# A change to a kernel

A Trainium2 kernel in raw Bass. Each change is traced through the code before it is run; then its result is given, and at the end why.

## The inputs

The reference program's inputs, by name, type and shape:

~~~text
x: float32 [16, 512, 256]
ctx_1024: float32 [16, 64, 256]
mask_SxS2_bk1: bool [512, 64]
L0_xattn_Wq: float32 [256, 256]
L0_xattn_Wk: float32 [256, 256]
L0_xattn_Wv: float32 [256, 256]
L0_xattn_wq_h: float32 [256, 16]
L0_xattn_bq_h: float32 [16]
L0_xattn_wk_h: float32 [256, 16]
L0_xattn_bk_h: float32 [16]
L0_xattn_wv_h: float32 [256, 16]
L0_xattn_bv_h: float32 [16]
L0_xattn_Wo: float32 [256, 256]
L0_ffn_w1: float32 [1024, 256]
L0_ffn_b1: float32 [1024]
L0_ffn_w2: float32 [256, 1024]
L0_ffn_b2: float32 [256]
~~~

## The kernel

This version passes the check below. Parts that the changes do not touch are left out, as marked.

~~~python
from contextlib import ExitStack
import concourse.bass as bass
from concourse import mybir
ALU = mybir.AluOpType
ACT = mybir.ActivationFunctionType
AX = mybir.AxisListType
F32 = mybir.dt.float32
F16 = mybir.dt.float16
BF16 = mybir.dt.bfloat16
U32 = mybir.dt.uint32
U8 = mybir.dt.uint8
P = 128
EPS = 1e-5
MASKED = -1000000000.0
X_SCALE = 2048.0
H_TOP = 2.0 ** 14
E_SCALE = 2.0 ** 15
MV_TOP = 2.0 ** 10
LEAST_BOUND = 1e-20
def xattn_ffn_kernel(nc, x, ctx_in, mask, Wq, Wk, Wv, wq_h, bq_h, wk_h, bk_h, wv_h, bv_h, Wo,
                     w1, b1, w2, b2, out):
    B, S, D = x.shape
    SK = ctx_in.shape[1]
    HD = wq_h.shape[1]
    H = w1.shape[0]
    T = S // P
    KD = D // P
    C = H // P
    KT = B * SK // P
    HALF = 512
    NH = B * SK // HALF
    SCORE_SCALE = float(HD) ** -0.5
    V_AT = 32
    POOL_HI = (1, 5, 6, 7)
    ACT_HI = (0, 2, 3, 4)
    TAIL = 2
    assert S == 512 and D == 256 and SK == 64 and HD == 16 and C == 8 and B % 2 == 0 and NH == 2
    x_v = x.rearrange("b (p j) d -> b p j d", p=P)
    out_v = out.rearrange("b (p j) d -> b p j d", p=P)
    with ExitStack() as stack:
        def sb(name, shape, dt=F32):
            return stack.enter_context(nc.sbuf_tensor(name, shape, dt))
        def sem(name):
            return stack.enter_context(nc.semaphore(name))
        ident = sb("ident", [P, P])
        ident16 = sb("ident16", [P, P], F16)
        ones = sb("ones", [P, P])
        sel = sb("sel", [P, V_AT + HD])
        wq_sb = sb("wq_sb", [P, KD, D])
        wk_sb = sb("wk_sb", [P, KD, D])
        wv_sb = sb("wv_sb", [P, KD, D])
        wo_sb = sb("wo_sb", [P, KD, D])
        wqT = sb("wqT", [P, KD, D])
        wkT = sb("wkT", [P, KD, D])
        wvT = sb("wvT", [P, KD, D])
# ... lines 56 to 78 left out
        neg1 = sb("neg1", [P, C * D], F16)
        neg2 = sb("neg2", [P, KD * H], F16)
        sgn1 = sb("sgn1", [P, C * D], F16)
# ... lines 82 to 94 left out
        inv_pow2 = sb("inv_pow2", [P, 1])
        h_scale = sb("h_scale", [P, 1])
        h_unscale = sb("h_unscale", [P, 1])
        abs2 = sb("abs2", [P, KD])
# ... lines 99 to 111 left out
        st = [sb(f"st{n}", [P, T, 2]) for n in range(2)]
        nmean = [sb(f"nmean{n}", [P, T]) for n in range(2)]
        vare = [sb(f"vare{n}", [P, T]) for n in range(2)]
        rstd = [sb(f"rstd{n}", [P, T]) for n in range(2)]
        nmr = [sb(f"nmr{n}", [P, T]) for n in range(2)]
        xh = [sb(f"xh{n}", [P, T, D]) for n in range(2)]
        xT_hi = sb("xT_hi", [P, KD, S], F16)
        xT_lo = sb("xT_lo", [P, KD, S], F16)
        sc = sb("sc", [P, T, SK])
        nmax = sb("nmax", [P, T])
        e_sb = sb("e_sb", [P, T, SK])
        e_hl = sb("e_hl", [P, T, 2, SK], F16)
        esum = sb("esum", [P, T])
        esum_scaled = sb("esum_scaled", [P, T])
        einv = sb("einv", [P, T])
        eT = sb("eT", [P, T, P], F16)
        x1 = sb("x1", [P, T, D])
        x1b = [sb(f"x1b{n}", [P, T, D]) for n in range(2)]
        x_hi = [sb(f"x_hi{n}", [P, KD, S], F16) for n in range(2)]
        x_lo = [sb(f"x_lo{n}", [P, KD, S], F16) for n in range(2)]
        h_sb = [sb(f"h_sb{n}", [P, S]) for n in range(4)]
        h_hi = [sb(f"h_hi{n}", [P, S], F16) for n in range(4)]
        h_lo = [sb(f"h_lo{n}", [P, S], F16) for n in range(4)]
        z_sb = [sb(f"z_sb{n}", [P, T, D]) for n in range(2)]
        psY = [stack.enter_context(nc.psum_tensor(f"psY{n}", [P, 512], F32)) for n in range(4)]
        psZ = [stack.enter_context(nc.psum_tensor(f"psZ{n}", [P, 512], F32)) for n in range(2)]
        psW = [stack.enter_context(nc.psum_tensor(f"psW{n}", [P, 512], F32)) for n in range(2)]
        loaded = {n: sem("ld_" + n) for n in
                  ("wq", "wk", "wv", "wo", "kq_heads", "v_head", "biases", "ctx", "mask", "w1", "w2", "b1", "b2")}
        consts = sem("consts")
        identity = sem("identity")
        gaps_zeroed = sem("gaps_zeroed")
        sel_ready = sem("sel_ready")
        bq_ready = sem("bq_ready")
        bias_abs_ready = sem("bias_abs_ready")
        kv_maxed = sem("kv_maxed")
        mags_ready = sem("mags_ready")
        mags_reduced = sem("mags_reduced")
        mv_steps = sem("mv_steps")
        mv_scales_ready = sem("mv_scales_ready")
        M_hi_copied = sem("M_hi_copied")
# ... lines 153 to 179 left out
        sgn1_ready = sem("sgn1_ready")
# ... lines 181 to 186 left out
        alpha1_ready = sem("alpha1_ready")
        scales_ready = sem("scales_ready")
        diag2_ready = sem("diag2_ready")
        alpha2_ready = sem("alpha2_ready")
# ... lines 191 to 196 left out
        x_turned = sem("x_turned")
        xT_hi_copied = sem("xT_hi_copied")
        xT_copied = sem("xT_copied")
        scored = sem("scored")
        sc_steps = sem("sc_steps")
        sc_maxed = sem("sc_maxed")
        exped = sem("exped")
        e_hi_done = sem("e_hi_done")
        e_split = sem("e_split")
        esum_used = sem("esum_used")
        einv_ready = sem("einv_ready")
        e_turned = sem("e_turned")
        eT_copied = sem("eT_copied")
        attended = sem("attended")
        x1_ready = sem("x1_ready")
        x1_turned = sem("x1_turned")
        hi_copied = sem("hi_copied")
        lo_copied = sem("lo_copied")
        y_ready = sem("y_ready")
        gelu_done = sem("gelu_done")
        hi_by_act = sem("hi_by_act")
        hi_by_pool = sem("hi_by_pool")
        h_lo_done = sem("h_lo_done")
        z_added = sem("z_added")
        z_scaled = sem("z_scaled")
        x1b_ready = sem("x1b_ready")
        out_ready = sem("out_ready")
        out_half_ready = sem("out_half_ready")
        wait_carrier = sem("wait_carrier")
        block = stack.enter_context(nc.Block())
        def val(i, par, per, n):
            return i * (2 * per) + (per * par + n)
        def dma_val(i, par):
            return i * 16 + 16 * (par // 2 + 1)
        def wait(eng, s, v):
            if not isinstance(v, int) or v > 0:
                eng.wait_ge(s, v)
        def wait_apart(eng, s, v):
            if not isinstance(v, int) or v > 0:
                eng.wait_ge(s, v)
                eng.sem_inc(wait_carrier, 1)
        def V_bank(n):
            return (psY + psZ + psZ)[n]
        def is_body(i, par, b):
            return isinstance(i, int) and 2 * i + par == b
        def has(i, par):
            return not isinstance(i, int) or 0 <= 2 * i + par < B
        def pipeline(eng, body, ahead=2):
            pairs = (B - ahead) // 2
            for b in range(-1, 2):
                body(b // 2, b % 2)
            with eng.Fori(1, pairs) as i:
                body(i, 0)
                body(i, 1)
            for b in range(2 * pairs, B + 1):
                body(b // 2, b % 2)
        @block.sync
        def _(sp):
            def rows(w):
                return w.rearrange("(k p) n -> p k n", p=P)
            def load_x(i, par):
                sp.dma_start(x_in[par % 2][:, :, :], x_v[i * 2 + par, :, :, :]) \
                  .then_inc(x_loaded[par % 2], 16)
# ... lines 260 to 274 left out
            def body(i, par):
                if has(i, par + 3):
                    wait(sp, x1_ready, val(i, par + 1, 1, 1))
                    load_x(i, par + 3)
                if is_body(i, par, B):
                    for n in range(2):
                        sp.wait_ge((out_ready, out_half_ready)[n], (B, 1)[n])
                        sp.dma_start(out_v[B - 1, :, 2 * n:2 * n + 2, :],
                                     z_sb[(B - 1) % 2][:, 2 * n:2 * n + 2, :]) \
                          .then_inc(out_stored[(B - 1) % 2], 16)
                elif has(i, par - 1):
                    wait(sp, out_ready, val(i, par - 1, 1, 1))
                    sp.dma_start(out_v[i * 2 + (par - 1), :, :, :], z_sb[(par - 1) % 2][:, :, :]) \
                      .then_inc(out_stored[(par - 1) % 2], 16)
            pipeline(sp, body, ahead=3)
            for n, s in enumerate(out_stored):
                sp.wait_ge(s, 16 * (B // 2 + n))
        @block.gpsimd
        def _(pool):
            nc.gpsimd.memset(ident[:, :], 0.0).then_inc(consts, 1)
            nc.gpsimd.memset(ident16[:, :], 0.0).then_inc(consts, 1)
            nc.gpsimd.memset(ones[:, :], 1.0).then_inc(consts, 1)
            nc.gpsimd.memset(mhalf[:, :], -0.5).then_inc(consts, 1)
            nc.gpsimd.memset(masked_sb[:, :, :], MASKED).then_inc(consts, 1)
            pool.wait_ge(consts, 2)
            for m in (ident, ident16):
                nc.gpsimd.affine_select(out=m[:, :], in_=m[:, :], compare_op=ALU.not_equal,
                                        fill=1.0, base=0, pattern=[[-1, P]],
                                        channel_multiplier=1).then_inc(identity, 1)
            pool.wait_ge(consts, 5)
            pool.wait_ge(identity, 2)
            nc.gpsimd.memset(wkvh[:, :, :], 0.0).then_inc(gaps_zeroed, 1)
            nc.gpsimd.memset(sel[:, :], 0.0).then_inc(gaps_zeroed, 1)
            nc.gpsimd.memset(mags[:, :], 0.0).then_inc(gaps_zeroed, 1)
            pool.wait_ge(gaps_zeroed, 3)
            def norm(i, par, n, src):
                wait_apart(pool, stats[n], val(i, par, 1, 1))
                nc.gpsimd.tensor_scalar(vare[n][:, :], st[n][:, :, 1], 1.0, EPS, ALU.mult, ALU.add) \
                    .then_inc(norm_steps[n], 1)
                nc.gpsimd.tensor_scalar(nmean[n][:, :], st[n][:, :, 0], -1.0, 1.0, ALU.mult,
                                        ALU.mult).then_inc(norm_steps[n], 1)
                wait(pool, norm_steps[n], val(i, par, 4, 2))
                nc.gpsimd.tensor_tensor(rstd[n][:, :], vare[n][:, :], mhalf[:, :], ALU.pow) \
                    .then_inc(norm_steps[n], 1)
                wait(pool, norm_steps[n], val(i, par, 4, 3))
                nc.gpsimd.tensor_tensor(nmr[n][:, :], nmean[n][:, :], rstd[n][:, :], ALU.mult) \
                    .then_inc(norm_steps[n], 1)
                wait(pool, (x_turned, x1_turned)[n], val(i, par - 1, KD, KD))
                wait_apart(pool, norm_steps[n], val(i, par, 4, 4))
                for j in range(T):
                    last = nc.gpsimd.tensor_scalar(xh[n][:, j, :], src[:, j, :],
                                                   rstd[n][:, j:j + 1], nmr[n][:, j:j + 1],
                                                   ALU.mult, ALU.add)
                last.then_inc(normed[n], 1)
            def top_of_hidden():
                pool.wait_ge(top_ready, 1)
                nc.gpsimd.partition_all_reduce(top_all[:, :], top[:, :], P,
                                               bass.bass_isa.ReduceOp.max).then_inc(top_reduced, 1)
            def hi(i, par, c):
                wait(pool, z_added, val(i, par, C, c - 3))
                wait_apart(pool, gelu_done, val(i, par, C, c + 1))
                nc.gpsimd.tensor_scalar(h_hi[c % 4][:, :], h_sb[c % 4][:, :], h_scale[:, :], 1.0,
                                        ALU.mult, ALU.mult).then_inc(hi_by_pool, 1)
            def body(i, par):
                if is_body(i, par, 0):
                    pool.wait_ge(scales_ready, 1)
                if has(i, par + 2) and not is_body(i, par, -1):
                    norm(i, par + 2, 0, x_in[par % 2])
                if has(i, par):
                    hi(i, par, 1)
                if has(i, par + 1):
                    norm(i, par + 1, 1, x1)
                if has(i, par):
                    hi(i, par, 5)
                    hi(i, par, 6)
                    hi(i, par, 7)
                if has(i, par - 1):
                    n = (par - 1) % 2
                    tiles = slice(0, 2) if is_body(i, par, B) else slice(0, T)
                    wait(pool, z_scaled, val(i, par - 1, 2, 1 if is_body(i, par, B) else 2))
                    wait(pool, x1b_ready, val(i, par - 1, 1, 1))
                    nc.gpsimd.tensor_tensor(z_sb[n][:, tiles, :], z_sb[n][:, tiles, :],
                                            x1b[n][:, tiles, :], ALU.add).then_inc(out_ready, 1)
                if has(i, par + 1):
                    n = (par + 1) % 2
                    wait(pool, x1_ready, val(i, par + 1, 1, 1))
                    wait(pool, out_ready, val(i, par - 1, 1, 1))
                    nc.gpsimd.tensor_tensor(x1b[n][:, :, :], x1[:, :, :],
                                            b2_bc[:, :].unsqueeze(1).to_broadcast([P, T, D]),
                                            ALU.add).then_inc(x1b_ready, 1)
            norm(0, 0, 0, x_in[0])
            pool.wait_ge(mags_ready, 4)
            nc.gpsimd.partition_all_reduce(mags_all[:, :], mags[:, :], P,
                                           bass.bass_isa.ReduceOp.max).then_inc(mags_reduced, 1)
            pool.wait_ge(mags_reduced, 1)
            norm(0, 1, 0, x_in[1])
            top_of_hidden()
            pool.wait_ge(loaded["b2"], 16)
            pipeline(pool, body)
        @block.scalar
        def _(act):
# ... lines 376 to 380 left out
            def copy_V(n):
                act.wait_ge(pe_V, n + 1)
                nc.scalar.activation(V_hl[:, 2 * n:2 * n + 2, 0, :],
                                     V_bank(n)[:, :].rearrange("p (b d) -> p b d", b=2),
                                     ACT.Copy, scale=mv_scale[:, 1:2]).then_inc(V_hi_copied, 1)
            def exp(i, par):
                wait(act, sc_maxed, val(i, par, 1, 1))
                wait(act, e_split, val(i, par - 1, 1, 1))
                wait(act, esum_used, val(i, par - 1, 1, 1))
                for j in range(T):
                    last = nc.scalar.activation(e_sb[:, j, :], sc[:, j, :], ACT.Exp,
                                                bias=nmax[:, j:j + 1], scale=1.0,
                                                accum_out=esum[:, j:j + 1])
                last.then_inc(exped, 1)
                wait(act, exped, val(i, par, 1, 1))
                wait(act, e_turned, val(i, par - 1, 1, 1))
                nc.scalar.activation(e_hl[:, :, 0, :], e_sb[:, :, :], ACT.Copy,
                                     scale=E_SCALE).then_inc(e_hi_done, 1)
            def gelu(i, par, c):
                wait(act, y_ready, val(i, par, C, c + 1))
                wait(act, h_lo_done, val(i, par, C, c - 3))
                nc.scalar.activation(h_sb[c % 4][:, :], psY[c % 4][:, :], ACT.Gelu,
                                     bias=b1_col[:, c:c + 1], scale=alpha1x[:, c:c + 1]) \
                    .then_inc(gelu_done, 1)
            def hi(i, par, c):
                wait(act, gelu_done, val(i, par, C, c + 1))
                wait(act, z_added, val(i, par, C, c - 3))
                nc.scalar.activation(h_hi[c % 4][:, :], h_sb[c % 4][:, :], ACT.Copy,
                                     scale=h_scale[:, :]).then_inc(hi_by_act, 1)
            def copy_xT(i, par):
                wait(act, scored, val(i, par - 1, 1, 1))
                for k in range(KD):
                    wait(act, x_turned, val(i, par, KD, k + 1))
                    nc.scalar.activation(xT_hi[:, k, :], psW[k][:, :], ACT.Copy,
                                         scale=X_SCALE).then_inc(xT_hi_copied, 1)
            act.wait_ge(pe_wT, 3)
            nc.scalar.activation(wvT[:, :, :].rearrange("p k n -> p (k n)"), psY[2][:, :],
                                 ACT.Copy).then_inc(wvT_copied, 1)
            def copy_values(n):
                act.wait_ge(khT_copied, n + 1)
                for h in range(2):
                    nc.scalar.activation(vhT[V_AT:, n * (B // 2):(n + 1) * (B // 2), h, :],
                                         psY[n][V_AT:V_AT + HD, :].rearrange("p (b t) -> p b t", t=SK),
                                         ACT.Identity, bias=bv_col[V_AT:, :], scale=1.0) \
                        .then_inc(vhT_copied, 1)
            def copy_M(n):
                for k in range(KD):
                    m = n * KD + k
                    act.wait_ge(pe_M, m + 1)
                    nc.scalar.activation(M_hl[:, k, n * (B // 2):(n + 1) * (B // 2), 0, :],
                                         (psY[2], psY[3], psZ[0], psZ[1])[m][:, :]
                                         .rearrange("p (b t) -> p b t", t=SK),
                                         ACT.Copy, scale=mv_scale[:, 0:1]).then_inc(M_hi_copied, 1)
            def copy_c(n):
                act.wait_ge(pe_c, n + 1)
                nc.scalar.activation(c_sb[:, n * HALF:(n + 1) * HALF], psY[n][:, :],
                                     ACT.Copy).then_inc(c_copied, 1)
            copy_values(0)
            copy_xT(0, 0)
# ... lines 440 to 452 left out
            def row_sums_2():
                act.wait_ge(loaded["w2"], 16)
                act.wait_ge(magnitudes1, 1)
                for k in range(KD):
                    last = nc.scalar.activation(magnitudes[:, k * H:(k + 1) * H], w2_sb[:, k, :], ACT.Abs,
                                                accum_out=abs2[:, k:k + 1])
                last.then_inc(magnitudes2, 1)
            def body(i, par):
                late, early, ffn = (has(i, par + d) for d in (1, 2, 0))
                if late:
                    wait(act, e_turned, val(i, par + 1, 1, 1))
                    wait(act, attended, val(i, par, 2, 2))
                    nc.scalar.activation(eT[:, :, :].rearrange("p j t -> p (j t)"),
                                         psW[0][:, :].bitcast(F16)[:, 0:T * P], ACT.Copy) \
                        .then_inc(eT_copied, 1)
                if is_body(i, par, -1):
                    copy_V(1)
                    row_sums_2()
                    copy_V(2)
                if is_body(i, par, 0):
                    act.wait_ge(alpha1_ready, 1)
                    act.wait_ge(b1_copied, 1)
                    act.wait_ge(scales_ready, 1)
                if ffn:
                    gelu(i, par, 0)
                    hi(i, par, 0)
                    gelu(i, par, 1)
                    gelu(i, par, 2)
                    gelu(i, par, 3)
                for b in range(2):
                    if is_body(i, par, b):
                        copy_V(4 + 2 * b)
                        copy_V(5 + 2 * b)
                if early:
                    copy_xT(i, par + 2)
                if is_body(i, par, -1):
                    copy_V(3)
                if ffn:
                    gelu(i, par, 4)
                    hi(i, par, 2)
                    hi(i, par, 3)
                    gelu(i, par, 5)
                    hi(i, par, 4)
                    gelu(i, par, 6)
                    gelu(i, par, 7)
                if late:
                    n = (par + 1) % 2
                    wait(act, y_ready, val(i, par - 1, C, C))
                    for m, k in enumerate(reversed(range(KD))):
                        wait(act, x1_turned, val(i, par + 1, KD, m + 1))
                        nc.scalar.activation(x_hi[n][:, k, :], psW[k][:, :], ACT.Copy,
                                             scale=X_SCALE).then_inc(hi_copied, 1)
                if is_body(i, par, -1):
                    act.wait_ge(pe_sgn, KD)
                    nc.scalar.activation(sgn1T[:, 1, :], psZ[1][:, :].bitcast(F16),
                                         ACT.Copy).then_inc(sgn1T_copied[1], 1)
                if early:
                    exp(i, par + 2)
            pipeline(act, body)
        @block.vector
        def _(dve):
            def raw_bn(n, src):
                for j in range(T):
                    last = nc.vector.bn_stats(st_raw[n][:, j, :], src[:, j, :])
                return last
            def bn(i, par, n):
                wait(dve, normed[n], val(i, par - 1, 1, 1))
                wait_apart(dve, raw_stats[n], val(i, par, 1, 1))
                for j in range(T):
                    last = nc.vector.bn_aggr(st[n][:, j, :], st_raw[n][:, j, :])
                last.then_inc(stats[n], 1)
            def lo(i, par, c):
                owner, chunks = (hi_by_act, ACT_HI) if c in ACT_HI else (hi_by_pool, POOL_HI)
                wait(dve, owner, val(i, par, len(chunks), chunks.index(c) + 1))
                nc.vector.scalar_tensor_tensor(out=h_lo[c % 4][:, :], in0=h_sb[c % 4][:, :],
                                               scalar=h_scale[:, :], in1=h_hi[c % 4][:, :],
                                               op0=ALU.mult, op1=ALU.subtract).then_inc(h_lo_done, 1)
            def scores(i, par):
                wait(dve, scored, val(i, par, 1, 1))
                wait(dve, exped, val(i, par - 1, 1, 1))
                b0 = i * (2 * SK) + par * SK
                ps = psW[0][:, :].rearrange("p (j n t) -> p j n t", j=T, n=2)
                nc.vector.scalar_tensor_tensor(
                    out=sc[:, :, :], in0=ps[:, :, 0, :], scalar=score_unscale[:, :],
                    in1=c_sb[:, bass.ds(b0, SK)].unsqueeze(1).to_broadcast([P, T, SK]),
                    op0=ALU.mult, op1=ALU.add).then_inc(sc_steps, 1)
                wait(dve, sc_steps, val(i, par, 3, 1))
                nc.vector.scalar_tensor_tensor(
                    out=sc[:, :, :], in0=ps[:, :, 1, :], scalar=score_unscale[:, :],
                    in1=sc[:, :, :], op0=ALU.mult, op1=ALU.add).then_inc(sc_steps, 1)
            def mask_and_max(i, par):
                wait_apart(dve, sc_steps, val(i, par, 3, 2))
                nc.vector.copy_predicated(sc[:, :, :], mask_sb[:, :, :], masked_sb[:, :, :]) \
                    .then_inc(sc_steps, 1)
                wait(dve, sc_steps, val(i, par, 3, 3))
                nc.vector.tensor_reduce(nmax[:, :], sc[:, :, :], AX.X, ALU.max, negate=True) \
                    .then_inc(sc_maxed, 1)
            def first_norm(i, par):
                n = par % 2
                wait(dve, x_loaded[n], dma_val(i, par))
                raw_bn(0, x_in[n]).then_inc(raw_stats[0], 1)
                bn(i, par, 0)
# ... lines 555 to 568 left out
            def minus_where_negative(neg, w_flat):
                nc.vector.tensor_scalar(neg[:, :], w_flat, 0.0, None, ALU.is_lt).then_inc(sgn_steps, 1)
            def signs(sgn, neg, w_flat, step, ready):
                dve.wait_ge(sgn_steps, step)
                nc.vector.scalar_tensor_tensor(out=sgn[:, :], in0=w_flat, scalar=0.0, in1=neg[:, :],
                                               op0=ALU.is_gt, op1=ALU.subtract).then_inc(ready, 1)
            def split_xT(i, par):
                for k in range(KD):
                    wait(dve, xT_hi_copied, val(i, par, KD, k + 1))
                    nc.vector.scalar_tensor_tensor(out=xT_lo[:, k, :], in0=psW[k][:, :], scalar=X_SCALE,
                                                   in1=xT_hi[:, k, :], op0=ALU.mult,
                                                   op1=ALU.subtract).then_inc(xT_copied, 1)
            def copy_V(n):
                dve.wait_ge(V_hi_copied, n + 1)
                nc.vector.scalar_tensor_tensor(
                    out=V_hl[:, 2 * n:2 * n + 2, 1, :],
                    in0=V_bank(n)[:, :].rearrange("p (b d) -> p b d", b=2),
                    scalar=mv_scale[:, 1:2], in1=V_hl[:, 2 * n:2 * n + 2, 0, :],
                    op0=ALU.mult, op1=ALU.subtract).then_inc(V_copied, 1)
# ... lines 588 to 593 left out
            for n, w in enumerate((wkT, wqT)):
                dve.wait_ge(pe_wT, n + 1)
                nc.vector.tensor_copy(w[:, :, :].rearrange("p k n -> p (k n)"), psY[n][:, :]) \
                    .then_inc(wT_copied, 1)
            dve.wait_ge(pe_kq_heads, 1)
            nc.vector.tensor_copy(wkvh[:, :, 0:HD], psY[3][:, D:D + KD * HD]
                                  .rearrange("p (k h) -> p k h", k=KD)).then_inc(kq_heads_copied, 1)
            nc.vector.tensor_copy(wqhT[:, :], psY[3][0:HD, 0:D]).then_inc(kq_heads_copied, 1)
            for k in range(KD):
                for n in range(NH):
# ... lines 604 to 616 left out
            dve.wait_ge(pe_v_head, 1)
            nc.vector.tensor_copy(wkvh[:, :, V_AT:], psY[1][:, 0:KD * HD]
                                  .rearrange("p (k h) -> p k h", k=KD)).then_inc(v_head_copied, 1)
            dve.wait_ge(pe_wo_b1, 1)
# ... lines 621 to 629 left out
            def largest_kv(n):
                dve.wait_ge(pe_kv, n + 1)
                nc.vector.tensor_reduce(kv_max[:, n:n + 1], psY[n][0:V_AT + HD, :], AX.X, ALU.max,
                                        apply_absolute_value=True).then_inc(kv_maxed, 1)
            def copy_keys(n):
                nc.vector.tensor_scalar(khT[:, n * HALF:(n + 1) * HALF], psY[n][0:HD, :],
                                        bk_col[:, :], SCORE_SCALE, ALU.add, ALU.mult) \
                    .then_inc(khT_copied, 1)
# ... lines 638 to 644 left out
            dve.wait_ge(bias_abs_ready, 2)
            for col, scale in ((0, SCORE_SCALE), (1, 1.0)):
                rows = slice(col * V_AT, col * V_AT + HD)
                nc.vector.tensor_scalar(mags[rows, col:col + 1], kv_max[rows, NH:], bias_abs[rows, :],
                                        scale, ALU.add, ALU.mult).then_inc(mags_ready, 1)
            copy_keys(1)
            dve.wait_ge(mags_reduced, 1)
# ... lines 652 to 668 left out
            for m, (k, n) in enumerate((k, n) for n in range(NH) for k in range(KD)):
                dve.wait_ge(M_hi_copied, m + 1)
                part = M_hl[:, k, n * (B // 2):(n + 1) * (B // 2), :, :]
                nc.vector.scalar_tensor_tensor(
                    out=part[:, :, 1, :], in0=(psY[2], psY[3], psZ[0], psZ[1])[m][:, :]
                    .rearrange("p (b t) -> p b t", t=SK), scalar=mv_scale[:, 0:1],
                    in1=part[:, :, 0, :], op0=ALU.mult, op1=ALU.subtract).then_inc(M_copied, 1)
# ... lines 676 to 680 left out
            def hidden_scales():
# ... lines 682 to 691 left out
                dve.wait_ge(scale_steps, 6)
                nc.vector.tensor_scalar(h_scale[:, :], inv_pow2[:, :], H_TOP, None,
                                        ALU.mult).then_inc(scales_ready, 1)
            def diagonals():
                dve.wait_ge(magnitudes2, 1)
                for k in range(KD):
                    nc.vector.tensor_scalar(diag2[:, k, :], ident[:, :], abs2[:, k:k + 1], 1.0 / H,
                                            ALU.mult, ALU.mult).then_inc(diag2_ready, 1)
            def copy_signs_2():
                for n in range(2):
                    dve.wait_ge(pe_sgn, KD + n + 1)
                    nc.vector.tensor_copy(sgn2T[:, 4 * n:4 * n + 4, :].rearrange("p c d -> p (c d)"),
                                          psZ[n][:, :].bitcast(F16)).then_inc(sgn2T_copied, 1)
            def scale_alpha2():
                dve.wait_ge(scales_ready, 1)
                dve.wait_ge(pe_alpha2, 1)
                nc.vector.tensor_scalar(alpha2_bc[:, :], psZ[0][:, 0:D], h_unscale[:, :], None,
                                        ALU.mult).then_inc(alpha2_ready, 1)
            def body(i, par):
                late, early, ffn, prev = (has(i, par + d) for d in (1, 2, 0, -1))
                if prev:
                    lo(i, par - 1, 6)
                    lo(i, par - 1, 7)
                if late:
                    wait(dve, exped, val(i, par + 1, 1, 1))
# ... lines 717 to 736 left out
                if prev:
                    m = (par - 1) % 2
                    wait(dve, z_added, val(i, par - 1, C, C))
                    if is_body(i, par, 1):
                        dve.wait_ge(alpha2_ready, 1)
# ... lines 742 to 750 left out
                    dve.wait_ge(z_scaled, 2 * B)
                    dve.wait_ge(x1b_ready, B)
                    nc.vector.tensor_tensor(z_sb[m][:, 2:4, :], z_sb[m][:, 2:4, :], x1b[m][:, 2:4, :],
                                            ALU.add).then_inc(out_half_ready, 1)
                if late:
                    m = (par + 1) % 2
                    wait(dve, einv_ready, val(i, par + 1, 1, 1))
                    wait(dve, x1b_ready, val(i, par, 1, 1))
                    for j in range(T):
                        if j % 2 == 0:
                            wait(dve, attended, val(i, par + 1, 2, j // 2 + 1))
                        last = nc.vector.scalar_tensor_tensor(
                            out=x1[:, j, :], in0=psW[j // 2][:, (j % 2) * D:(j % 2 + 1) * D],
                            scalar=einv[:, j:j + 1], in1=x_in[m][:, j, :], op0=ALU.mult, op1=ALU.add)
                    last.then_inc(x1_ready, 1)
                    wait(dve, x1_ready, val(i, par + 1, 1, 1))
                    raw_bn(1, x1).then_inc(raw_stats[1], 1)
                    bn(i, par + 1, 1)
                if ffn:
                    lo(i, par, 0)
                for b in range(2):
                    if is_body(i, par, b):
                        copy_V(4 + 2 * b)
                        copy_V(5 + 2 * b)
                if early:
                    split_xT(i, par + 2)
                if is_body(i, par, 0):
                    copy_signs_2()
                if is_body(i, par, -1):
                    signs(sgn1, neg1, w1_flat, 1, sgn1_ready)
                if ffn:
                    lo(i, par, 1)
                    lo(i, par, 2)
                    lo(i, par, 3)
                if early:
                    scores(i, par + 2)
                if ffn:
                    lo(i, par, 4)
                if early:
                    mask_and_max(i, par + 2)
                if is_body(i, par, -1):
                    copy_V(2)
                    dve.wait_ge(pe_sgn, 1)
                    nc.vector.tensor_copy(sgn1T[:, 0, :], psZ[0][:, :].bitcast(F16)) \
                        .then_inc(sgn1T_copied[0], 1)
                if ffn:
                    lo(i, par, 5)
                if late:
                    m = (par + 1) % 2
                    for n, k in enumerate(reversed(range(KD))):
                        wait(dve, hi_copied, val(i, par + 1, KD, n + 1))
                        nc.vector.scalar_tensor_tensor(out=x_lo[m][:, k, :], in0=psW[k][:, :],
                                                       scalar=X_SCALE, in1=x_hi[m][:, k, :],
                                                       op0=ALU.mult, op1=ALU.subtract) \
                            .then_inc(lo_copied, 1)
# ... lines 806 to 810 left out
        def _(pe):
            def turn_square(n, w, name):
                pe.wait_ge(loaded[name], 16)
                for k in range(KD):
                    for m in range(KD):
                        last = nc.tensor.transpose(psY[n][:, k * D + m * P:k * D + (m + 1) * P],
                                                   w[:, m, k * P:(k + 1) * P], ident[:, :])
                last.then_inc(pe_wT, 1)
            def turn_context():
                pe.wait_ge(loaded["ctx"], 16)
                for k in range(KD):
                    for h in range(NH):
                        ps = (psZ[0], psZ[1], psW[0], psW[1])[k * NH + h]
                        for t in range(HALF // P):
                            last = nc.tensor.transpose(ps[:, t * P:(t + 1) * P],
                                                       ctx_sb[:, h * (HALF // P) + t, k * P:(k + 1) * P],
                                                       ident[:, :])
                        last.then_inc(pe_ctxT, 1)
            def key_and_query_heads():
                pe.wait_ge(loaded["kq_heads"], 32)
                pe.wait_ge(wT_copied, 1)
                for m in range(KD):
                    at = D + m * HD
                    for k in range(KD):
                        nc.tensor.matmul(psY[3][:, at:at + HD], wkT[:, k, m * P:(m + 1) * P],
                                         kh_sb[:, k, :], start=(k == 0), stop=(k == KD - 1))
                pe.wait_ge(wT_copied, 2)
                for k in range(KD):
                    last = nc.tensor.matmul(psY[3][0:HD, 0:D], qh_sb[:, k, :], wqT[:, k, :],
                                            start=(k == 0), stop=(k == KD - 1))
                last.then_inc(pe_kq_heads, 1)
            def value_head():
                pe.wait_ge(loaded["v_head"], 16)
                pe.wait_ge(wvT_copied, 1)
                for m in range(KD):
                    for k in range(KD):
                        last = nc.tensor.matmul(psY[1][:, m * HD:(m + 1) * HD], wvT[:, k, m * P:(m + 1) * P],
                                                vh_sb[:, k, :], start=(k == 0), stop=(k == KD - 1))
                last.then_inc(pe_v_head, 1)
            def wo_blocks_and_b1():
                pe.wait_ge(sel_ready, 1)
                pe.wait_ge(loaded["wo"], 16)
                pe.wait_ge(loaded["b1"], 16)
                pe.wait_ge(ctxT_copied, 3)
                for k in range(KD):
                    nc.tensor.matmul(psW[0][0:V_AT + HD, 0:D], sel[:, :], wo_sb[:, k, :],
                                     start=(k == 0), stop=(k == KD - 1))
                nc.tensor.transpose(psW[0][:, D:D + C], b1_row[:, :], ident[0:C, 0:C]).then_inc(pe_wo_b1, 1)
            def keys_and_values():
                pe.wait_ge(kq_heads_copied, 2)
                pe.wait_ge(v_head_copied, 1)
                pe.wait_ge(ctxT_copied, 4)
                for n in range(NH):
                    for k in range(KD):
                        last = nc.tensor.matmul(psY[n][0:V_AT + HD, :], wkvh[:, k, :],
                                                ctxT[:, k, n * HALF:(n + 1) * HALF],
                                                start=(k == 0), stop=(k == KD - 1))
                    last.then_inc(pe_kv, 1)
            def score_weights(n):
                pe.wait_ge(khT_copied, n + 1)
                for k in range(KD):
                    nc.tensor.matmul((psY[2], psY[3], psZ[0], psZ[1])[n * KD + k][:, :],
                                     wqhT[:, k * P:(k + 1) * P], khT[:, n * HALF:(n + 1) * HALF],
                                     start=True, stop=True).then_inc(pe_M, 1)
            def score_constants(n):
                pe.wait_ge(bq_ready, 1)
                pe.wait_ge(vhT_copied, 2 * n + 2)
                nc.tensor.matmul(psY[n][:, :], bq_rep[:, :], khT[:, n * HALF:(n + 1) * HALF],
                                 start=True, stop=True).then_inc(pe_c, 1)
            def values(n):
# ... lines 881 to 887 left out
                elif n < 6:
                    pe.wait_ge(sgn1T_copied[n - 4], 1)
                    pe.wait_ge(alpha2_ready, 1)
                else:
                    pe.wait_ge(z_scaled, 2)
                for m in range(2):
# ... lines 894 to 897 left out
            def turn_signs_1():
                pe.wait_ge(sgn1_ready, 1)
                pe.wait_ge(M_copied, 4)
                for k in range(KD):
                    ps = psZ[k][:, :].bitcast(F16)
                    for c in range(C):
                        last = nc.tensor.transpose(ps[:, c * P:(c + 1) * P],
                                                   sgn1[:, c * D + k * P:c * D + (k + 1) * P], ident16[:, :])
                    last.then_inc(pe_sgn, 1)
            def turn_signs_2():
                pe.wait_ge(sgn2_ready, 1)
                pe.wait_ge(V_copied, 6)
                for n in range(2):
                    ps = psZ[n][:, :].bitcast(F16)
                    for c in range(4):
                        for k in range(KD):
                            a = k * H + (4 * n + c) * P
                            last = nc.tensor.transpose(ps[:, c * D + k * P:c * D + (k + 1) * P],
                                                       sgn2[:, a:a + P], ident16[:, :])
                    last.then_inc(pe_sgn, 1)
            def sum_alpha2():
                pe.wait_ge(diag2_ready, 2)
                pe.wait_ge(sgn1T_copied[0], 1)
                for k in range(KD):
                    last = nc.tensor.matmul(psZ[0][:, k * P:(k + 1) * P], ones[:, :], diag2[:, k, :],
                                            start=True, stop=True)
                last.then_inc(pe_alpha2, 1)
            def turn_x(i, par, n):
                wait(pe, normed[n], val(i, par, 1, 1))
                if n == 0:
                    wait(pe, x1_ready, val(i, par - 1, 1, 1))
                else:
                    wait(pe, xT_copied, val(i, par + 1, KD, KD) if has(i, par + 1) else 0)
                    wait(pe, x1_ready, val(i, par, 1, 1))
                for k in (range(KD) if n == 0 else reversed(range(KD))):
                    if n == 1 and k == 0 and has(i, par + 1):
                        wait(pe, sc_steps, val(i, par + 1, 3, 2))
                    for j in range(T):
# ... lines 936 to 938 left out
            def score(i, par):
                wait(pe, xT_copied, val(i, par, KD, KD))
                for j in range(T):
                    for n, (k, part) in enumerate((k, part) for k in range(KD) for part in (xT_hi, xT_lo)):
                        last = nc.tensor.matmul(psW[0][:, j * 2 * SK:(j + 1) * 2 * SK],
                                                part[:, k, j * P:(j + 1) * P],
                                                M_hl[:, k, i * 2 + par, :, :].rearrange("p n t -> p (n t)"),
                                                start=(n == 0), stop=(n == 2 * KD - 1))
                last.then_inc(scored, 1)
            def turn_e(i, par):
                wait(pe, e_split, val(i, par, 1, 1))
                wait(pe, lo_copied, val(i, par - 1, KD, KD))
                ps = psW[0][:, :].bitcast(F16)
                for j in range(T):
                    last = nc.tensor.transpose(ps[:, j * P:(j + 1) * P],
                                               e_hl[:, j, :, :].rearrange("p n t -> p (n t)"),
                                               ident16[:, :])
                last.then_inc(e_turned, 1)
            def attend(i, par):
                wait(pe, eT_copied, val(i, par, 1, 1))
                wait(pe, lo_copied, val(i, par - 1, KD, KD))
                wait(pe, xT_copied, val(i, par, KD, KD))
                for j in range(T):
                    for n in range(2):
                        last = nc.tensor.matmul(psW[j // 2][:, (j % 2) * D:(j % 2 + 1) * D],
                                                eT[:, j, :], V_hl[:, i * 2 + par, n, :],
                                                start=(n == 0), stop=(n == 1))
                    if j % 2:
                        last.then_inc(attended, 1)
            def first_product(i, par, c):
                if c == 0:
                    wait(pe, lo_copied, val(i, par, KD, KD))
                if is_body(i, par, 0) and c < 4:
                    pe.wait_ge(V_copied, c + 1)
                wait(pe, gelu_done, val(i, par, C, c - 3))
                slot = par % 2
                n = 0
                for k in range(KD):
                    for part in (x_hi, x_lo):
                        last = nc.tensor.matmul(psY[c % 4][:, :], sgn1T[:, k, c * P:(c + 1) * P],
                                                part[slot][:, k, :], start=(n == 0), stop=(n == 2 * KD - 1))
                        n += 1
                last.then_inc(y_ready, 1)
            def second_product(i, par, c):
                wait(pe, h_lo_done, val(i, par, C, c + 1))
                if c == 0:
                    wait(pe, z_scaled, val(i, par - 1, 2, 2))
                for j in range(T):
                    for n, part in enumerate((h_hi, h_lo)):
                        last = nc.tensor.matmul(psZ[j // 2][:, (j % 2) * D:(j % 2 + 1) * D],
                                                part[c % 4][:, j * P:(j + 1) * P], sgn2T[:, c, :],
                                                start=(c == 0 and n == 0 and j % 2 == 0),
                                                stop=(c == C - 1 and n == 1 and j % 2 == 1))
                last.then_inc(z_added, 1)
            def body(i, par):
                late, early, ffn, prev = (has(i, par + d) for d in (1, 2, 0, -1))
                if is_body(i, par, 0):
                    for k in range(KD):
                        pe.wait_ge(sgn1T_copied[k], 1)
                if ffn:
                    first_product(i, par, 0)
                if prev:
                    for c in range(C - TAIL, C):
                        second_product(i, par - 1, c)
                if late:
                    turn_e(i, par + 1)
                if ffn:
                    first_product(i, par, 1)
                if is_body(i, par, -1):
                    pe.wait_ge(V_copied, 1)
                if late:
                    attend(i, par + 1)
                if is_body(i, par, 0):
                    sum_alpha2()
                if is_body(i, par, -1):
                    values(2)
                if ffn:
                    first_product(i, par, 2)
                    first_product(i, par, 3)
                for b in range(2):
                    if is_body(i, par, b):
                        values(4 + 2 * b)
                        values(5 + 2 * b)
                if ffn:
                    first_product(i, par, 4)
                    first_product(i, par, 5)
                if early:
                    turn_x(i, par + 2, 0)
                if is_body(i, par, -1):
                    values(3)
                if ffn:
                    first_product(i, par, 6)
                if is_body(i, par, 0):
                    turn_signs_2()
                if ffn:
                    first_product(i, par, 7)
                    if is_body(i, par, 0):
                        pe.wait_ge(sgn2T_copied, 2)
                    if is_body(i, par, 1):
                        pe.wait_ge(V_copied, B // 2)
                    second_product(i, par, 0)
                if early:
                    score(i, par + 2)
                if is_body(i, par, -1):
                    turn_signs_1()
                if ffn:
                    second_product(i, par, 1)
                    second_product(i, par, 2)
                if late:
                    turn_x(i, par + 1, 1)
                if ffn:
                    for c in range(3, C - TAIL):
                        second_product(i, par, c)
# ... lines 1052 to 1073 left out
_INS = ['x', 'ctx_1024', 'mask_SxS2_bk1', 'L0_xattn_Wq', 'L0_xattn_Wk', 'L0_xattn_Wv', 'L0_xattn_wq_h',
        'L0_xattn_bq_h', 'L0_xattn_wk_h', 'L0_xattn_bk_h', 'L0_xattn_wv_h', 'L0_xattn_bv_h',
        'L0_xattn_Wo', 'L0_ffn_w1', 'L0_ffn_b1', 'L0_ffn_w2', 'L0_ffn_b2']
def kernel(**inputs):
# ... lines 1078 to 1083 left out
    for name in _INS:
        a = _np.ascontiguousarray(inputs[name])
        arrays[f"in_{name}"] = a
        args.append(nc.dram_tensor(f"in_{name}", a.shape, _mybir.dt.from_np(a.dtype), kind="ExternalInput").ap())
    out = nc.dram_tensor("out_x", arrays["in_x"].shape, _mybir.dt.float32, kind="ExternalOutput").ap()
# ... lines 1089 to 1092 left out
~~~

## The check

Each version is built for the chip and then run in the instruction-level simulator with its race detector on. The run must end, and the outputs must be finite and agree with the reference within bounds. A version can fail by a data race, a semaphore race, a deadlock, NaN or inf, wrong values, a read of memory that it has not written, or a refusal by the build. The simulator fills memory that was never written with NaN and refuses most reads of bytes that still belong to an earlier tile.

## Change 1, to the kernel above

~~~diff
--- before.py
+++ after.py
@@ -31,8 +31,6 @@
     NH = B * SK // HALF
     SCORE_SCALE = float(HD) ** -0.5
     V_AT = 32
-    POOL_HI = (1, 5, 6, 7)
-    ACT_HI = (0, 2, 3, 4)
     TAIL = 2
     assert S == 512 and D == 256 and SK == 64 and HD == 16 and C == 8 and B % 2 == 0 and NH == 2
     x_v = x.rearrange("b (p j) d -> b p j d", p=P)
@@ -129,7 +127,6 @@
         x1b = [sb(f"x1b{n}", [P, T, D]) for n in range(2)]
         x_hi = [sb(f"x_hi{n}", [P, KD, S], F16) for n in range(2)]
         x_lo = [sb(f"x_lo{n}", [P, KD, S], F16) for n in range(2)]
-        h_sb = [sb(f"h_sb{n}", [P, S]) for n in range(4)]
         h_hi = [sb(f"h_hi{n}", [P, S], F16) for n in range(4)]
         h_lo = [sb(f"h_lo{n}", [P, S], F16) for n in range(4)]
         z_sb = [sb(f"z_sb{n}", [P, T, D]) for n in range(2)]
@@ -214,8 +211,7 @@
         lo_copied = sem("lo_copied")
         y_ready = sem("y_ready")
         gelu_done = sem("gelu_done")
-        hi_by_act = sem("hi_by_act")
-        hi_by_pool = sem("hi_by_pool")
+        h_hi_done = sem("h_hi_done")
         h_lo_done = sem("h_lo_done")
         z_added = sem("z_added")
         z_scaled = sem("z_scaled")
@@ -330,24 +326,11 @@
                 pool.wait_ge(top_ready, 1)
                 nc.gpsimd.partition_all_reduce(top_all[:, :], top[:, :], P,
                                                bass.bass_isa.ReduceOp.max).then_inc(top_reduced, 1)
-            def hi(i, par, c):
-                wait(pool, z_added, val(i, par, C, c - 3))
-                wait_apart(pool, gelu_done, val(i, par, C, c + 1))
-                nc.gpsimd.tensor_scalar(h_hi[c % 4][:, :], h_sb[c % 4][:, :], h_scale[:, :], 1.0,
-                                        ALU.mult, ALU.mult).then_inc(hi_by_pool, 1)
             def body(i, par):
-                if is_body(i, par, 0):
-                    pool.wait_ge(scales_ready, 1)
                 if has(i, par + 2) and not is_body(i, par, -1):
                     norm(i, par + 2, 0, x_in[par % 2])
-                if has(i, par):
-                    hi(i, par, 1)
                 if has(i, par + 1):
                     norm(i, par + 1, 1, x1)
-                if has(i, par):
-                    hi(i, par, 5)
-                    hi(i, par, 6)
-                    hi(i, par, 7)
                 if has(i, par - 1):
                     n = (par - 1) % 2
                     tiles = slice(0, 2) if is_body(i, par, B) else slice(0, T)
@@ -398,15 +381,14 @@
                                      scale=E_SCALE).then_inc(e_hi_done, 1)
             def gelu(i, par, c):
                 wait(act, y_ready, val(i, par, C, c + 1))
-                wait(act, h_lo_done, val(i, par, C, c - 3))
-                nc.scalar.activation(h_sb[c % 4][:, :], psY[c % 4][:, :], ACT.Gelu,
+                nc.scalar.activation(psY[c % 4][:, :], psY[c % 4][:, :], ACT.Gelu,
                                      bias=b1_col[:, c:c + 1], scale=alpha1x[:, c:c + 1]) \
                     .then_inc(gelu_done, 1)
             def hi(i, par, c):
                 wait(act, gelu_done, val(i, par, C, c + 1))
                 wait(act, z_added, val(i, par, C, c - 3))
-                nc.scalar.activation(h_hi[c % 4][:, :], h_sb[c % 4][:, :], ACT.Copy,
-                                     scale=h_scale[:, :]).then_inc(hi_by_act, 1)
+                nc.scalar.activation(h_hi[c % 4][:, :], psY[c % 4][:, :], ACT.Copy,
+                                     scale=h_scale[:, :]).then_inc(h_hi_done, 1)
             def copy_xT(i, par):
                 wait(act, scored, val(i, par - 1, 1, 1))
                 for k in range(KD):
@@ -474,11 +456,9 @@
                     act.wait_ge(b1_copied, 1)
                     act.wait_ge(scales_ready, 1)
                 if ffn:
-                    gelu(i, par, 0)
-                    hi(i, par, 0)
-                    gelu(i, par, 1)
-                    gelu(i, par, 2)
-                    gelu(i, par, 3)
+                    for c in range(4):
+                        gelu(i, par, c)
+                        hi(i, par, c)
                 for b in range(2):
                     if is_body(i, par, b):
                         copy_V(4 + 2 * b)
@@ -488,13 +468,9 @@
                 if is_body(i, par, -1):
                     copy_V(3)
                 if ffn:
-                    gelu(i, par, 4)
-                    hi(i, par, 2)
-                    hi(i, par, 3)
-                    gelu(i, par, 5)
-                    hi(i, par, 4)
-                    gelu(i, par, 6)
-                    gelu(i, par, 7)
+                    for c in range(4, C):
+                        gelu(i, par, c)
+                        hi(i, par, c)
                 if late:
                     n = (par + 1) % 2
                     wait(act, y_ready, val(i, par - 1, C, C))
@@ -522,9 +498,8 @@
                     last = nc.vector.bn_aggr(st[n][:, j, :], st_raw[n][:, j, :])
                 last.then_inc(stats[n], 1)
             def lo(i, par, c):
-                owner, chunks = (hi_by_act, ACT_HI) if c in ACT_HI else (hi_by_pool, POOL_HI)
-                wait(dve, owner, val(i, par, len(chunks), chunks.index(c) + 1))
-                nc.vector.scalar_tensor_tensor(out=h_lo[c % 4][:, :], in0=h_sb[c % 4][:, :],
+                wait(dve, h_hi_done, val(i, par, C, c + 1))
+                nc.vector.scalar_tensor_tensor(out=h_lo[c % 4][:, :], in0=psY[c % 4][:, :],
                                                scalar=h_scale[:, :], in1=h_hi[c % 4][:, :],
                                                op0=ALU.mult, op1=ALU.subtract).then_inc(h_lo_done, 1)
             def scores(i, par):
@@ -970,7 +945,7 @@
                     wait(pe, lo_copied, val(i, par, KD, KD))
                 if is_body(i, par, 0) and c < 4:
                     pe.wait_ge(V_copied, c + 1)
-                wait(pe, gelu_done, val(i, par, C, c - 3))
+                wait(pe, h_lo_done, val(i, par, C, c - 3))
                 slot = par % 2
                 n = 0
                 for k in range(KD):
~~~

### Trace

1. The diff, hunk by hunk.
 - The constants `POOL_HI` and `ACT_HI` go.
 - The four SBUF buffers `h_sb`, each [P, S] F32, go.
 - Semaphores `hi_by_act` and `hi_by_pool` become one, `h_hi_done`.
 - gpsimd: `hi` and its four calls go, with their waits on `z_added` and `gelu_done`, and the body-0 wait on `scales_ready`.
 - scalar `gelu`: output becomes `psY[c % 4]`, in place; the wait on `h_lo_done` goes.
 - scalar `hi`: input becomes `psY[c % 4]`; it increments `h_hi_done`.
 - scalar `body`: gelu and hi alternate for c = 0..3, then for c = 4..7.
 - vector `lo`: waits on `h_hi_done`, `in0` becomes `psY[c % 4]`.
 - tensor `first_product`: the wait on `gelu_done` becomes `wait(pe, h_lo_done, val(i, par, C, c - 3))`.

2. Sizes. The asserts give SK = 64 and NH = 2, and `NH = B * SK // HALF` with even B gives B from 16 up to 22; the vhT/M layout `n * (B // 2)` with 512 columns fits B = 16. C = 8, KD = 2, T = 4. For body b, `val` yields 2·per·i + per·par + n, so per·b + n.

3. Are the new operands legal? `gelu` reads and writes F32 [P, 512] in PSUM on ScalarE. ScalarE may read PSUM and write 4-byte dtypes there. `lo` has one PSUM tensor input (`psY`) and one SBUF tensor input (`h_hi`); the VectorE limit of one PSUM tensor input holds. `h_scale` is an SBUF pointer scalar starting at partition 0, like `h_hi`. Legal.

4. Do the removed gpsimd waits protect anything left? Pool no longer reads `h_scale`, `h_sb` or writes `h_hi`, so `scales_ready`, `z_added` and `gelu_done` have no Pool consumer. `norm` keeps its waits on `stats`, `norm_steps` and `x_turned`/`x1_turned`. The `x1b` write keeps `x1_ready` and `out_ready` of b-1. Those accesses never leaned on the hi waits in the printed lines.

5. Order on psY[c % 4]. PE writes chunk c and increments `y_ready`; ACT waits for 8b + c + 1, writes in place and increments `gelu_done`; `hi` waits for that, then increments `h_hi_done`; DVE `lo` waits for 8b + c + 1 on it and increments `h_lo_done`. The next writer of the bank is PE's chunk c+4, waiting for `h_lo_done` ≥ 8b + (c+4) - 3 = 8b + c + 1. For c = 0 of body b it waits for 8b - 3, which is `lo` of chunk 4 of body b-1, the last user of psY[0]. Bank by bank the accesses are separated; `wait(pe, h_lo_done` closes the collision question.

6. h_hi and h_lo reuse. `hi` waits for `z_added` ≥ 8b + c - 3, so `second_product` of chunk c-4 is done. That product itself waited on `h_lo_done` of c-4, so `lo` has read the old `h_hi`, and `h_lo` is free too. Every count of `h_hi_done` comes from ACT in chunk order 0..7, so its counts are unambiguous.

7. New question: PE now waits on DVE, and DVE's queue holds more than `lo`. Does the wait make a circle? List each queue in body 0 (i = 0, par = 0), where `late`, `early` and `ffn` are true and `prev` is false.
 - PE: fp0, turn_e(1), fp1, attend(1), sum_alpha2, fp2, fp3, values(4), values(5), fp4, fp5, turn_x(2, 0), fp6, turn_signs_2, fp7, second_product(0), score(2), and so on.
 - ACT: eT copy for 1, waits, gelu0 hi0 ... gelu3 hi3, copy_V(4), copy_V(5), copy_xT(2), then gelu4 hi4 onward.
 - DVE: partly unseen lines, x1 for batch 1, lo(0), copy_V(4), copy_V(5), split_xT(2), copy_signs_2, lo(1), lo(2), lo(3), scores(2), lo(4), and so on.

8. PE thresholds in body 0: fp0 to fp3 have c - 3 ≤ 0, and `wait` skips them. fp4 needs `h_lo_done` ≥ 1. DVE supplies it with lo(0), whose `h_hi_done` ≥ 1 comes from hi(0), whose `z_added` threshold of -3 is skipped. So fp4 can pass.

9. fp5 needs `h_lo_done` ≥ val(0, 0, 8, 2) = 2. The second increment comes from lo(0, 0, 1), since `then_inc(h_lo_done, 1)` occurs in `lo` and the printed body-0 order has lo(1) after `split_xT(i, par + 2)`. No `prev` exists at body 0, so chunks 6 and 7 contribute nothing.

10. `split_xT(0, 2)` first does `wait(dve, xT_hi_copied, val(i, par, KD, k + 1))` = 2·2 + 1 = 5. The increments come from `copy_xT`, two per batch. Batch 0 is copied in the prologue and batch 1 in body -1, giving 4. The fifth belongs to `copy_xT(0, 2)` on ACT in body 0.

11. `copy_xT(0, 2)` does `wait(act, x_turned, val(i, par, KD, k + 1))` = 5. PE's turns of batches 0 and 1 supply 4: batch 1 is `turn_x(i, par + 2, 0)` in body -1, and batch 0 is needed by the prologue `copy_xT(0, 0)`. The fifth comes from `turn_x(0, 2, 0)`. The increment itself is among the left-out lines of turn_x, but the counts of the passing version fix its place, as this call is what turns batch 2.

12. On PE, `turn_x(i, par + 2, 0)` is printed after `first_product(i, par, 5)`. PE's queue cannot reach it while its sequencer waits for `h_lo_done` ≥ 2: MATMULs keep program order, and the reordering TensorE has is the pull-ahead of weight loads, not a skip of a waiting semaphore command followed by transposes.

13. The circle: PE at fp5 waits for lo(1); DVE is in split_xT(2), ahead of lo(1), waiting for ACT; ACT is in copy_xT(2), waiting for turn_x(2, 0); PE holds that behind fp5. Could an unseen line break it? The unseen DVE lines 717 to 736 lie before lo(0), in body 0 ahead of the circle, and PE's `body` is shown up to the `second_product` loop. None sits between the calls listed.

14. Why the earlier order ran: fp5 waited for `gelu_done` ≥ 2, and ACT does gelu0 to gelu3 before copy_xT(2), so PE reached turn_x(2) without DVE. The old code put no edge from lo(1) to fp5.

15. Does anything fail before that? Body -1 has `ffn` false, so only the ordinary preparation runs there. In body 0, fp0 to fp3 keep `V_copied` ≥ c + 1 before overwriting the V banks. hi(0) to hi(3) have `z_added` thresholds -3 to 0, all skipped. ACT waits for `alpha1_ready`, `b1_copied` and `scales_ready` first, and `lo` inherits `h_scale` through `h_hi_done`. No earlier fault appears.

16. Even past body 0 the second half looks tight but open: hi(4) needs second_product(0), which follows fp7, needing lo(3), available from hi(3). Only the split_xT placement closes a cycle.

17. Weighing: buffer order and operand legality hold, while the wait cycle among PE, DVE and ACT in body 0 is independent of timing. The forecast is a deadlock with PE at first_product 5 of the first batch.

Verdict before the run: it deadlocks (chance of passing: 2 in 100).

### Result

The version deadlocked.

~~~text
DeadlockException: Deadlock detected!
simulate(): machine quiescent with 23 timeline(s) still parked — deadlock:
  core 0 I-1147: parked on SemWait { wait: SyncWait { sync_type: semaphore, id: 177, ant_name: Some("xT_hi_copied"), wait_mode: sem_ge_imm, wait_value: Some(5), wait_reg: None }, receive_overhead_ns: 7 }
  core 0 I-1837: parked on SemWait { wait: SyncWait { sync_type: semaphore, id: 197, ant_name: Some("h_lo_done"), wait_mode: sem_ge_imm, wait_value: Some(2), wait_reg: None }, receive_overhead_ns: 29 }
[cut]
~~~

## Trying a fix

Step 13 found this circle. I-1147 is DVE's wait in `split_xT(0, 2)` for `xT_hi_copied` 5; I-1837 is PE's wait in `first_product` 5 for `h_lo_done` 2. The message is cut, so most of the 23 parked timelines stay unseen. `lo(1)` must precede `split_xT`.

~~~diff
--- before.py
+++ after.py
@@ -748,4 +748,8 @@
                         copy_V(4 + 2 * b)
                         copy_V(5 + 2 * b)
+                if ffn:
+                    lo(i, par, 1)
+                    lo(i, par, 2)
+                    lo(i, par, 3)
                 if early:
                     split_xT(i, par + 2)
@@ -754,8 +758,4 @@
                 if is_body(i, par, -1):
                     signs(sgn1, neg1, w1_flat, 1, sgn1_ready)
-                if ffn:
-                    lo(i, par, 1)
-                    lo(i, par, 2)
-                    lo(i, par, 3)
                 if early:
                     scores(i, par + 2)
~~~

`lo(1)` to `lo(3)` need only `first_product` 1 to 3 and ACT's `hi`, all ahead of `turn_x`. The move also opens a second circle: `copy_signs_2` awaits `turn_signs_2`, which stands behind `first_product` 6 and so behind `lo(2)`. `lo(4)` may stay, since `second_product` 0 and `score` precede its first need. Counts keep their order. The risk left is a race hidden by the deadlock, or a dependency in left-out lines; neither looks likely. Chance of passing: 88 in 100.

The patched version passed the check.

The pass confirms the new DVE order in the simulator (the patched version was not run on a chip). It cures the fault and adds no wait, but `split_xT` now follows `lo(3)` in every body with both; `lo(2)` and `lo(3)` could follow `split_xT`, as long as `lo(2)` stays ahead of `copy_signs_2`. No run tested the second circle alone. "must precede" is too strong: `turn_x` ahead of chunk 5 opens the first circle. "need only" fails in later bodies, where `hi` waits for `z_added`.

## Why change 1 failed

The rule comes from the code: each engine passes its waits in program order, so a wait cannot be met by work queued behind it. In the original kernel the same PE point waited on `gelu_done`, which ACT supplied before `copy_xT`. A chip would hang too: the Trainium skill's hang guide names unsatisfiable semaphore waits as a cause, and its TensorE page lets only weight loads move ahead.

The trace in hindsight. The forecast before the first run was right, by the right cause. Steps 9 to 12 decided it.

Step 16 is false: "Only the split_xT placement closes a cycle". `copy_signs_2()` closes another in body 0. Chunk 6 waits for `h_lo_done` ≥ 6 - 3 = 3, from `lo(i, par, 2)`, behind `copy_signs_2`, whose first wait is `pe_sgn` ≥ KD + 0 + 1 = 3, from `turn_signs_2` behind chunk 6. PE did not reach chunk 6 in the failing run, so that circle is read from the code; the patched version lacks it.

Step 14 says too much with "without DVE". In the original kernel PE still waits on DVE before `turn_x(2, 0)`, for `alpha2_ready` in `values(4)` for instance; what it did not need there was `lo(1)`.

Step 11 rested on the left-out increment of `x_turned` in `turn_x`, inferred from counts. The parked DVE wait fits that inference. The deadlock settles the doubt in step 13 about unseen lines breaking the circle.

To carry over. When a buffer-free wait moves to a different engine's semaphore, walk that engine's whole queue ahead of each needed increment, one-off calls such as `copy_signs_2` included, and check that none waits, directly or through a third engine, on work behind the new wait. After finding one cycle, repeat the walk for the next chunks.
